# A change to a kernel

A Trainium2 kernel in raw Bass. Each change is traced through the code before it is run; then its result is given, and at the end why.

## The inputs

From the reference program:

~~~python
kernel_name = 'mk_gnn_resnorm_d2_gnn_r8_2656a6'
~~~

The reference program's inputs, by name, type and shape:

~~~text
x: float32 [12500, 32]
src: int32 [200000]
dst: int32 [200000]
edge_attr_3: float32 [200000, 3]
edge_weight: float32 [200000]
L1_gnn_w1: float32 [1, 64]
L1_gnn_b1: float32 [64]
L1_gnn_w2: float32 [64, 384]
L1_gnn_b2: float32 [384]
~~~

## The kernel

This version passes the check below. Parts that the changes do not touch are left out, as marked.

~~~python
import math
from contextlib import ExitStack
import concourse.bass as bass
from concourse import mybir
F32 = mybir.dt.float32
BF16 = mybir.dt.bfloat16
I32 = mybir.dt.int32
ALU = mybir.AluOpType
ACT = mybir.ActivationFunctionType
AX = mybir.AxisListType
P = 128
E = 200000
N = 12500
D = 32
MUL = 8
H = 64
RD = 6 * MUL * MUL
T = 16
COLS = 1568
BATCHES = COLS // T
PAIRS = BATCHES // 2
NPP = 98
SG = 3
SIZES = (3, 3, 3, 3, 2, 2)
GROUPS = len(SIZES)
FIRST = [sum(SIZES[:g]) for g in range(GROUPS)]
NC = 7
# ... lines 28 to 36 stand in the diff
SPAN_PAIRS = PAIRS // SPANS
SENTINEL = P * NPP
EPS = 1e-5
SPARE = P * NPP + 1
RC = NPP
# ... lines 42 to 54 left out
    def mark(self, ins):
        ins.then_inc(self.sem, 1)
        self.n += 1
    def settle(self):
        self.eng.wait_ge(self.sem, self.base + self.n)
def build_program(nc, x, src, dst, edge_attr, edge_weight, w1, b1, w2, b2, out):
    with ExitStack() as ctx:
        def sb(name, shape, dt=F32):
            return ctx.enter_context(nc.sbuf_tensor(name, shape, dt))
        def sem(name):
            return ctx.enter_context(nc.semaphore(name))
        def pair(name):
# ... lines 67 to 76 left out
        src_all = sb("src_all", [P, COLS + 2 * DEEP * T], I32)
        dst_i = sb("dst_i", [P, COLS], I32)
# ... lines 79 to 100 left out
        deg = sb("deg", [P, NPP])
        ones = sb("ones", [P, NPP])
        has_edge = sb("has_edge", [P, NPP])
        inv_deg = sb("inv_deg", [P, NPP])
        pos = sb("pos", [P, NPP], I32)
# ... lines 106 to 114 stand in the diff
        wtmp = sb("wtmp", [P, MUL * MUL])
        w1_col = sb("w1_col", [H, 1])
        b1_col = sb("b1_col", [H, 1])
        idx = [sb(f"idx{k}", [P, T], I32) for k in range(2)]
        idx_deep = [sb(f"idx_deep{q}", [P, DEEP * T], I32) for q in range(2)]
# ... lines 120 to 129 left out
        hid = [sb(f"hid{k}", [P, T * P]) for k in range(2)]
        halves = [room.rearrange("p (v t o) -> p v t o", t=T, o=D) for room in
                  (unit[:, :, :].rearrange("p t c -> p (t c)")[:, 0:T * D * MUL], x_room[:, :])]
        ngot = [room[:, 0:NPP // 2 * D].rearrange("p (c j f) -> p c j f", j=NC, f=D) for room in hid]
        nout = [sb(f"nout{k}", [P, NC, D]) for k in range(2)]
        pick = [sb(f"pick{k}", [P, NC, P]) for k in range(2)]
        got_deep = ([got[k][:, :, :] for k in range(2)]
                    + [room[k][:, :, :, :, :].rearrange("p t a b v -> p t (a b v)") for room in (f_along, f_across) for k in range(2)]
# ... lines 138 to 158 left out
        chunk6 = hid[0][:, 0:RC * 6].rearrange("p (t c) -> p t c", c=6)
        heads6 = sb("heads6", [P, 6])
        wt_out = [sb(f"wt_out{k}", [P, P]) for k in range(2)]
        prod = [sb(f"prod{k}", [P, 4, D // MUL, 2 * MUL, MUL]) for k in range(2)]
        sq = prod[0][:, :, :, :, :].rearrange("p a b c d -> p (a b c d)")
        part = sb("part", [P, 3, T, 3, MUL])
        back = sb("back", [P, 3, T, 3, MUL])
        span_room = x1_sb[:, :, :].rearrange("p j f -> p (j f)")
# ... lines 167 to 176 stand in the diff
        nsq = prod[1][:, :, :, :, :].rearrange("p a b c d -> p (a b c d)")[:, 0:NC * D].rearrange("p (j f) -> p j f", f=D)
        mean = sb("mean", [P, NC])
# ... lines 179 to 189 stand in the diff
        loaded_attr = sem("loaded_attr")
        loaded_w = sem("loaded_w")
        loaded_x = sem("loaded_x")
        loaded_net = sem("loaded_net")
        consts_made = sem("consts_made")
        pool_step = sem("pool_step")
        pool_go = sem("pool_go")
        dve_step = sem("dve_step")
# ... lines 198 to 204 left out
        w_stored = pair("w_stored")
# ... lines 206 to 209 left out
        hot_ready = sem("hot_ready")
# ... lines 211 to 215 left out
        found_ready = sem("found_ready")
        selected = sem("selected")
# ... lines 218 to 221 left out
        got1_landed = [sem(f"got1_landed_{k}") for k in range(DEEP)]
# ... lines 223 to 226 left out
        runs_stored = pair("runs_stored")
        hid_loaded = pair("hid_loaded")
        hid_ready = sem("hid_ready")
        frame_loaded = pair("frame_loaded")
        got2_landed = pair("got2_landed")
# ... lines 232 to 241 left out
        frame_b_loaded = pair("frame_b_loaded")
# ... lines 243 to 251 left out
        nout_stored = [pair(f"nout_stored{k}") for k in range(2)]
# ... lines 253 to 276 left out
        def spread(ap, axis, n):
            a = ap.unsqueeze(axis)
            shape = list(a.shape)
            shape[axis] = n
            return a.to_broadcast(shape)
        def load_nodes_or_edges(eng, tile, flat, per, done):
# ... lines 283 to 286 left out
            eng.dma_start(tile[LAST:P, 0:rest], flat[LAST * per:].unsqueeze(0)).then_inc(done, 16)
# ... lines 288 to 291 left out
        def _(sp):
            sp.wait_ge(pads_set, 2)
            load_nodes_or_edges(sp, dst_i, dst, COLS, loaded_dst)
            sp.dma_start(next_i[0:LAST - 1, :], dst[COLS:LAST * COLS].rearrange("(p t) -> p t", t=COLS)[:, 0:2]
                         ).then_inc(next_loaded, 16)
            sp.dma_start(next_i[LAST - 1:LAST, :], dst[LAST * COLS:LAST * COLS + 2].unsqueeze(0)
                         ).then_inc(next_loaded, 16)
            sp.wait_ge(pads_set, 3)
            load_nodes_or_edges(sp, src_all, src, COLS, loaded_src)
# ... lines 301 to 307 left out
            sp.dma_start(w2_sb[H:H + 1, :], b2.unsqueeze(0)).then_inc(loaded_net, 16)
            sp.dma_start(w1_col[:, :], w1.rearrange("a h -> h a")).then_inc(loaded_net, 16)
            sp.dma_start(b1_col[:, :], b1.unsqueeze(1)).then_inc(loaded_net, 16)
            with sp.If(unsorted(sp)):
# ... lines 312 to 318 left out
                with sp.Fori(0, COLS // RC) as c:
                    sp.wait_ge(u_chunk_free, c + 1)
                    sp.dma_start(chunk6.rearrange("p t c -> p (t c)"),
                                 sorted_d.rearrange("(p t) c -> p (t c)", p=P)[:, bass.ds(c * (RC * 6), RC * 6)]
# ... lines 323 to 331 left out
            def layer0(i):
                for k in range(2):
                    b = 2 * i + k
                    sp.wait_ge(runs_turned, b + 1)
                    sp.dma_start(run_rows[0][:, bass.ds(b * (T * D), T * D)],
# ... lines 337 to 342 left out
            def nodes0(i):
                for k in range(2):
                    c = 2 * i + k
                    sp.wait_ge(nout_ready[0], c + 1)
                    sp.dma_start(x1_rows[:, bass.ds(c * (NC * D), NC * D)],
# ... lines 348 to 351 left out
            def back_frame(b, k):
                if not isinstance(b, int) or b > 1:
                    sp.wait_ge(back_ready, b - 1)
                sp.dma_start(frame_b[k][:, :, :, :].rearrange("p t c a -> p (t c a)"),
                             frame_rows[:, bass.ds(b * (T * 9), T * 9)]).then_inc(frame_b_loaded[k], 16)
            def store_runs2(b, k):
                sp.wait_ge(runs_turned, BATCHES + b + 1)
                sp.dma_start(run_rows[1][:, bass.ds(b * (T * D), T * D)],
                             runs_t[k][:, :, :].rearrange("p t f -> p (t f)")).then_inc(runs_stored[k], 16)
            def layer1(i):
                for k in range(2):
                    b = 2 * i + k
                    if not isinstance(b, int) or b > 1:
# ... lines 365 to 371 left out
                    sp.dma_start(hid[k][0:H, :],
                                 weight_t[bass.ds(b * T, T), :].rearrange("t p -> (t p)").partition_broadcast(H)
                                 ).then_inc(hid_loaded[k], 16)
                    sp.dma_start(frame[k][:, :, :, :].rearrange("p t c a -> p (t c a)"),
                                 frame_rows[:, bass.ds(b * (T * 9), T * 9)]).then_inc(frame_loaded[k], 16)
                    if not isinstance(b, int) or b > 0:
                        back_frame(b - 1, 1 - k)
                    if not isinstance(b, int) or b > 2:
# ... lines 380 to 382 left out
            with sp.Fori(2, PAIRS) as i:
                layer1(i)
            back_frame(BATCHES - 1, 1)
            for b in range(BATCHES - 3, BATCHES):
                store_runs2(b, b % 2)
            out_rows = out.rearrange("n f -> (n f)")[0:LAST * NPP * D].rearrange("(p j) -> p j", p=LAST)
            def nodes1(i):
                for k in range(2):
                    c = 2 * i + k
                    sp.wait_ge(nout_ready[1], c + 1)
                    for lo, hi in ((0, 112), (112, LAST)):
                        sp.dma_start(out_rows[lo:hi, bass.ds(c * (NC * D), NC * D)],
# ... lines 395 to 398 left out
            sp.dma_start(out[LAST * NPP:N, :].rearrange("n f -> (n f)").unsqueeze(0),
# ... lines 400 to 404 left out
        def _(pool):
# ... lines 406 to 410 left out
            pool.iota(node_i[:, :], pattern=[[1, NPP]], base=0, channel_multiplier=NPP).then_inc(consts_made, 1)
# ... lines 412 to 415 left out
            pool.iota(first_i[:, :], pattern=[[NPP, P]], base=0, channel_multiplier=0).then_inc(consts_made, 1)
            pool.iota(block_row_i[:, :], pattern=[[P, BL]], base=0, channel_multiplier=1).then_inc(consts_made, 1)
            pool.iota(spare_i[:, :], pattern=[[0, 1]], base=SPARE, channel_multiplier=1).then_inc(consts_made, 1)
            with pool.If(unsorted(pool)):
                pool.wait_ge(u_start_stored, 32)
                with pool.Fori(0, COLS) as t:
                    pool.wait_ge(u_column, t + 1)
                    pool.sem_inc(u_pool, 1)
                    pool.indirect_dma_start(first_free[:, :], None, start_d,
                                            bass.IndirectOffsetOnAxis(ap=col_i[:, :], axis=0)
# ... lines 426 to 428 left out
                    pool.indirect_dma_start(sorted_d, bass.IndirectOffsetOnAxis(ap=place_i[:, :], axis=0),
                                            edge6[:, :], None).then_inc(u_edges_stored, 16)
                    pool.indirect_dma_start(start_d, bass.IndirectOffsetOnAxis(ap=start_i[:, :], axis=0),
                                            next_free[:, :], None).then_inc(u_next_stored, 16)
            def layer0(i, first):
                for q in range(2):
                    pool.wait_ge(idx_deep_ready, 2 * i + q + 1)
# ... lines 436 to 446 stand in the diff
                                                                              axis=0)
                                                    ).then_inc(got1_landed[k], 16)
            layer0(0, True)
            with pool.Fori(1, SPANS) as i:
                layer0(i, False)
            def runs_in_dram(layer):
                pool.wait_ge(runs_stored[0], 16 * PAIRS * (layer + 1))
                pool.wait_ge(runs_stored[1], 16 * PAIRS * (layer + 1))
# ... lines 455 to 457 left out
            def nodes(layer, table):
                for c in range(CHUNKS):
# ... lines 460 to 462 left out
                    for j in range(c * NC, (c + 1) * NC):
                        pool.indirect_dma_start(ngot[c % 2][:, c // 2, j - c * NC, :], None, table,
                                                bass.IndirectOffsetOnAxis(ap=pos[:, j:j + 1], axis=0)
                                                ).then_inc(ngot_landed[c], 16)
# ... lines 467 to 473 stand in the diff
                for k in range(2):
                    b = 2 * i + k
                    pool.wait_ge(idx_ready, b + 1)
                    if rounds > 0:
# ... lines 478 to 480 left out
                    for t in range(T):
# ... lines 482 to 484 left out
                        pool.indirect_dma_start(got[k][:, t, :], None, x1_d,
                                                bass.IndirectOffsetOnAxis(ap=idx[k][:, t:t + 1], axis=0)
# ... lines 487 to 489 left out
            with pool.Fori(1, PAIRS) as i:
# ... lines 491 to 493 left out
            pool.wait_ge(radial_ready, GROUPS * BATCHES)
# ... lines 495 to 497 left out
        def _(act):
            for c in range((COLS + P - 1) // P):
# ... lines 500 to 503 left out
                act.copy(wt_out[c % 2][0:w, :], ps_m[0:w, c % 2, 0:P]).then_inc(w_copied, 1)
            def spread_masks(b, k, done):
                act.copy(masks[k][:, :, 1:T],
                         spread(same[:, bass.ds(b * T + 1, T - 1)], 1, D)).then_inc(done, 1)
            def turn_runs(k, done):
                act.copy(runs_t[k][:, :, :], runs[k][:, :, :].rearrange("p f t -> p t f")
# ... lines 510 to 516 stand in the diff
                if not isinstance(b, int) or pairs_before > 0:
                    act.wait_ge(runs_stored[k], 16 * pairs_before)
                turn_runs(k, runs_turned)
            def layer0(i, first):
                for j in range(2 * DEEP):
                    b, k, q = 2 * DEEP * i + j, j % 2, j // DEEP
# ... lines 523 to 529 stand in the diff
                    else:
                        turn0(b - 1, 1 - k, DEEP * i + (j - 1) // 2)
                    if j % DEEP == DEEP - 1:
                        act.copy(idx_deep[q][:, :], src_all[:, bass.ds((2 * i + q + 2) * (DEEP * T), DEEP * T)]
                                 ).then_inc(idx_deep_ready, 1)
# ... lines 535 to 539 left out
            turn0(BATCHES - 1, 1, PAIRS - 1)
# ... lines 541 to 547 left out
            def masks2(b, k):
                if not isinstance(b, int) or b > 1:
                    act.wait_ge(scanned, BATCHES + b - 1)
                spread_masks(b, k, masks2_ready)
            def carry_and_turn(b, k):
                act.wait_ge(scanned, BATCHES + b + 1)
                if not isinstance(b, int) or b > 1:
                    act.wait_ge(runs_stored[k], 8 * (2 * PAIRS + b - k))
                else:
                    act.wait_ge(runs_stored[k], 16 * PAIRS)
                turn_runs(k, runs_turned)
            def relu(k, loads):
                act.wait_ge(hid_loaded[k], 16 * loads)
                act.activation(hid[k][0:H, :], hid[k][0:H, :], ACT.Relu, bias=b1_col[:, :],
                               scale=w1_col[:, :]).then_inc(hid_ready, 1)
            def layer1(i, last=False):
                for k in range(2):
                    b = 2 * i + k
                    if not isinstance(b, int) or b > 1:
                        masks2(b - 2, k)
                    act.wait_ge(got2_landed[k], 16 * T * (i + 1))
                    if not isinstance(b, int) or b > 1:
                        act.wait_ge(multiplied, GROUPS * (b - 1))
                    act.copy(f_along[k][:, :, :, 0, :], spread(got[k][:, :, 0:MUL], 2, 2)).then_inc(f0_copied, 1)
                    act.copy(idx[k][:, :], src_all[:, bass.ds((b + 2) * T, T)]).then_inc(idx_ready, 1)
                    act.wait_ge(rotated_in, b + 1)
                    act.copy(f_across[k][:, :, 1, 0, :], f_across[k][:, :, 0, 1, :]).then_inc(turned_copied, 1)
                    act.activation(f_across[k][:, :, 1, 1, :], f_across[k][:, :, 0, 0, :], ACT.Copy,
                                   scale=-1.0).then_inc(turned_copied, 1)
                    if not (last and k == 1):
                        relu(1 - k, i + 1 + k)
                    if not isinstance(b, int) or b > 1:
# ... lines 580 to 584 left out
            with act.Fori(2, PAIRS - 1) as i:
                layer1(i)
            layer1(PAIRS - 1, True)
            for b in (BATCHES - 2, BATCHES - 1):
# ... lines 589 to 592 left out
        def _(pe):
            pe.wait_ge(worse_ready, 1)
            pe.matmul(ps_m[0:1, 0, 0:1], worse[:, :], ones[:, 0:1], start=True, stop=True).then_inc(worse_summed, 1)
            pe.wait_ge(loaded_w, 48)
            pe.wait_ge(consts_made, 6)
            with pe.If(unsorted(pe)):
                pe.wait_ge(u_hot, 1)
                pe.matmul(ps_r[:, 0, 0, 0:NPP], hot_p[1][:, 0, :], hot_p[1][:, 0, 0:NPP], start=True, stop=False,
                          skip_group_check=True).then_inc(u_hot_free, 1)
                with pe.Fori(0, BATCHES) as b:
                    pe.wait_ge(u_hot, b + 2)
                    for t in range(T):
                        mm = pe.matmul(ps_r[:, 0, 0, 0:NPP], hot_p[0][:, t, :], hot_j[0][:, t, :], start=False,
                                       stop=False, skip_group_check=True)
                    mm.then_inc(u_hot_free, 1)
                pe.matmul(ps_r[:, 0, 0, 0:NPP], hot_p[1][:, 0, :], hot_p[1][:, 0, 0:NPP], start=False, stop=True,
                          skip_group_check=True).then_inc(u_hot_free, 1)
                pe.wait_ge(u_local, 1)
                pe.matmul(ps_r[:, 1, 0, 0:1], before_p[:, :], tail[:, 0:1], start=True, stop=True).then_inc(u_base, 1)
                with pe.Fori(0, COLS) as t:
                    pe.wait_ge(u_column, t + 1)
                    pe.matmul(ps_m[:, 1, 0:P], alike[:, :], ident[:, :], start=True, stop=True
# ... lines 615 to 617 left out
            for c in range(turns):
# ... lines 619 to 621 left out
                pe.transpose(ps_m[0:w, c % 2, 0:P], w_sb[:, c * P:c * P + w], ident[:, :]).then_inc(w_turned, 1)
            pe.wait_ge(w_copied, turns)
            counts = ps_r[:, 0, 0, 0:NPP]
            def count(b, k, first, last):
                pe.wait_ge(hot_ready, b + 1)
                for t in range(T):
                    mm = pe.matmul(counts, hot_p[k][:, t, :], hot_j[k][:, t, :],
# ... lines 629 to 649 stand in the diff
                                           start=(a == 0 and n == 0), stop=(a == BL - 1 and n == 2))
                    mm.then_inc(found_ready, 1)
# ... lines 652 to 662 stand in the diff
                layer0(i, False, False)
            layer0(PAIRS - 1, False, True)
            pe.wait_ge(local_ready, 1)
            pe.matmul(ps_r[:, 1, 0, 0:1], before_p[:, :], upto[:, NPP - 1:NPP], start=True, stop=True
                      ).then_inc(base_ready, 1)
            def nodes(i, layer, first):
                for k in range(2):
                    c = 2 * i + k
                    pe.wait_ge(pick_ready[layer], c + 1)
                    if not first:
                        pe.wait_ge(ngot_used[layer], c - 1)
                    for j in range(NC):
                        mm = pe.matmul(ps_m[:, k, j * D:(j + 1) * D], pick[k][:, j, :], tail[:, :],
                                       start=True, stop=True)
                    mm.then_inc(carry_ready[layer], 1)
# ... lines 678 to 681 left out
            def add_halves(b, k, vs):
                if vs[0] == 0:
                    pe.wait_ge(halves_ready, GROUPS * (b + 1))
                    if not isinstance(b, int) or b > 1:
                        pe.wait_ge(scanned, BATCHES + b - 1)
                for v in vs:
                    mm = pe.matmul(terms2[k].rearrange("p o t -> p t o"), ident[:, :], halves[k][:, v, :, :],
                                   start=(v == 0), stop=(v == MUL - 1))
                if vs[-1] == MUL - 1:
                    mm.then_inc(summed, 1)
            def add_last_halves(lo, hi):
                pe.wait_ge(halves_ready, GROUPS * (BATCHES - 1) + (FIRST + [T]).index(hi))
                for v in range(MUL):
                    mm = pe.matmul(terms2[1].rearrange("p o t -> p t o")[:, lo:hi, :], ident[:, :], halves[1][:, v, lo:hi, :],
                                   start=(v == 0), stop=(v == MUL - 1))
                if hi == T:
                    mm.then_inc(summed, 1)
            def add_axes(b, k, back=back):
                pe.wait_ge(back_ready, b + 1)
                for a in range(3):
                    mm = pe.matmul(terms2[k][:, MUL:D, :].rearrange("p (u i) t -> p t i u", i=3), ident[:, :],
                                   back[:, a], start=(a == 0), stop=(a == 2))
                mm.then_inc(axes_summed, 1)
            def radial(b, k, g):
                if not isinstance(b, int) or b > 0 or g > 1:
                    pe.wait_ge(multiplied, GROUPS * b + g - 1)
                for t in range(SIZES[g]):
                    col = (FIRST[g] + t) * P
                    mm = pe.matmul(ps_r[:, g % 2, t, 0:RD], hid[k][:, col:col + P], wc[:, :], start=True, stop=True)
                mm.then_inc(radial_ready, 1)
            def layer1(i):
                for k in range(2):
# ... lines 714 to 717 left out
                    if not isinstance(b, int) or b > 0:
                        add_halves(b - 1, 1 - k, (0, 1, 2))
                    if not isinstance(b, int) or b > 1:
                        add_axes(b - 2, k)
                    radial(b, k, 2)
                    if not isinstance(b, int) or b > 0:
                        add_halves(b - 1, 1 - k, (3, 4))
                    radial(b, k, 3)
                    if not isinstance(b, int) or b > 0:
                        add_halves(b - 1, 1 - k, (5, 6))
                    radial(b, k, 4)
                    if not isinstance(b, int) or b > 0:
# ... lines 730 to 736 left out
            with pe.Fori(2, PAIRS) as i:
                layer1(i)
            pe.wait_ge(scanned, 2 * BATCHES - 2)
            for lo, hi in ((0, FIRST[3]), (FIRST[3], FIRST[5]), (FIRST[5], T)):
                add_last_halves(lo, hi)
            add_axes(BATCHES - 2, 0)
            add_axes(BATCHES - 1, 1, part)
# ... lines 744 to 748 left out
        def _(dve):
            s = Steps(dve, dve_step)
            dve.memset(dst_i[96:P, E_REST:COLS], SENTINEL).then_inc(pads_set, 1)
            dve.memset(next_i[:, :], SENTINEL + 1).then_inc(pads_set, 1)
            dve.memset(src_all[96:P, E_REST:COLS], 0).then_inc(pads_set, 1)
# ... lines 754 to 759 left out
            s.mark(dve.tensor_tensor(rest_f[:, 1:COLS], dst_i[:, 1:COLS], dst_i[:, 0:COLS - 1], ALU.is_lt))
            dve.wait_ge(next_loaded, 32)
            s.mark(dve.tensor_tensor(rest_f[:, 0:1], next_i[:, 0:1], dst_i[:, COLS - 1:COLS], ALU.is_lt))
            s.settle()
            dve.tensor_reduce(worse[:, :], rest_f[:, :], AX.X, ALU.add).then_inc(worse_ready, 1)
            dve.wait_ge(worse_summed, 1)
            dve.tensor_copy(flag[:, :], ps_m[0:1, 0, 0:1]).then_inc(flag_ready, 1)
            s.mark(dve.tensor_copy(dst_f[:, :], dst_i[:, :]))
# ... lines 768 to 771 left out
            s.mark(dve.tensor_copy(block_row[:, :], block_row_i[:, :]))
            dve.tensor_copy(ident_b[:, :], ident[:, :]).then_inc(codes_ready, 1)
            s.settle()
            s.mark(dve.tensor_scalar(iota, first_node[:, :], 1.0 / NPP, None, ALU.mult))
            def split_dst():
                quot, over = inv_len, sq[:, 0:COLS]
                s.mark(dve.tensor_scalar(dst_i[:, :], dst_f[:, :], 0.5 - NPP / 2.0, 1.0 / NPP, ALU.add, ALU.mult))
                s.settle()
                s.mark(dve.tensor_copy(quot[:, :], dst_i[:, :]))
                s.settle()
                s.mark(dve.scalar_tensor_tensor(rest_f[:, :], quot[:, :], -float(NPP), dst_f[:, :], ALU.mult, ALU.add))
                s.settle()
                s.mark(dve.tensor_scalar(over, rest_f[:, :], float(NPP), None, ALU.is_ge))
                s.settle()
                s.mark(dve.tensor_tensor(dst_p[:, :], quot[:, :], over, ALU.add))
                s.mark(dve.scalar_tensor_tensor(dst_j[:, :], over, -float(NPP), rest_f[:, :], ALU.mult, ALU.add))
                s.settle()
            def make_hot(b, k):
                cut = bass.ds(b * T, T)
                s.mark(dve.tensor_tensor(hot_p[k][:, :, :], spread(iota, 1, T),
                                         spread(dst_p[:, cut], 2, P), ALU.is_equal))
                return dve.tensor_tensor(hot_j[k][:, :, :], spread(iota[:, 0:NPP], 1, T),
                                         spread(dst_j[:, cut], 2, NPP), ALU.is_equal)
# ... lines 795 to 801 left out
            def sort_edges():
# ... lines 803 to 810 left out
                rounds(BATCHES, 1, count_batch)
                dve.wait_ge(u_hot_free, BATCHES + 2)
                s.mark(dve.tensor_copy(deg[:, :], ps_r[:, 0, 0, 0:NPP]))
# ... lines 814 to 818 left out
                s.mark(dve.tensor_copy(below[:, :], ps_r[:, 1, 0, 0:1]))
# ... lines 820 to 825 left out
                def place_column(t):
                    one = bass.ds(t, 1)
                    s.mark(dve.tensor_scalar(col_f[:, :], dst_f[:, one], 0.0, None, ALU.add))
                    s.mark(dve.tensor_scalar(edge6[:, 0:1], src_all[:, one], 0.0, None, ALU.add))
                    s.mark(dve.tensor_scalar(edge6[:, 1:2], dst_f[:, one], 0.0, None, ALU.add))
                    s.mark(dve.tensor_scalar(edge6[:, 2:3], w_sb[:, one], 0.0, None, ALU.add))
                    s.mark(dve.tensor_scalar(edge6[:, 3:6], unit[:, one, :].rearrange("p a c -> p (a c)"), 0.0, None,
# ... lines 833 to 835 left out
                    dve.tensor_copy(alike[:, :], col_f[:, 0:1].to_broadcast([P, P])).then_inc(u_column, 1)
                    dve.wait_ge(u_spread, t + 1)
                    s.mark(dve.tensor_scalar(alike[:, :], ps_m[:, 1, 0:P], col_f[:, 0:1], None, ALU.is_equal))
                    s.settle()
                    s.mark(dve.tensor_tensor(later[:, :], alike[:, :], before_p[:, :], ALU.mult))
                    s.mark(dve.tensor_reduce(alike_n[:, :], alike[:, :], AX.X, ALU.add))
                    s.settle()
                    s.mark(dve.tensor_reduce(later_n[:, :], later[:, :], AX.X, ALU.add))
# ... lines 844 to 858 left out
                def take_chunk(c):
                    cut = bass.ds(c * RC, RC)
                    dve.wait_ge(u_chunk, 16 * (c + 1))
                    s.mark(dve.tensor_scalar(src_all[:, cut], chunk6[:, :, 0], 0.0, None, ALU.add))
# ... lines 863 to 879 left out
            for q in range(2):
                dve.tensor_copy(idx_deep[q][:, :], src_all[:, q * DEEP * T:(q + 1) * DEEP * T]).then_inc(idx_deep_ready, 1)
            for k in range(2):
                dve.tensor_copy(idx[k][:, :], src_all[:, k * T:(k + 1) * T]).then_inc(idx_ready, 1)
            s.mark(dve.memset(same[:, 0:1], 0.0))
            dve.wait_ge(loaded_w, 48)
            s.settle()
            dve.tensor_copy(src_all[:, COLS:COLS + 2 * DEEP * T], src_all[:, 0:2 * DEEP * T]).then_inc(edges_ready, 1)
            dve.tensor_tensor(same[:, 1:COLS], dst_f[:, 1:COLS], dst_f[:, 0:COLS - 1], ALU.is_equal
# ... lines 889 to 900 stand in the diff
                    s.settle()
                    s.mark(dve.tensor_scalar(whole, node_f, 0.5 - size / 2.0, 1.0 / size, ALU.add, ALU.mult))
                    s.settle()
                    s.mark(dve.tensor_copy(quot, whole))
                    s.settle()
                    s.mark(dve.scalar_tensor_tensor(left, quot, -float(size), node_f, ALU.mult, ALU.add))
                    s.settle()
                    s.mark(dve.tensor_scalar(over, left, float(size), None, ALU.is_ge))
                    s.settle()
                    s.mark(dve.tensor_tensor(quot, quot, over, ALU.add))
                    s.mark(dve.scalar_tensor_tensor(node_f, over, -float(size), left, ALU.mult, ALU.add))
                    s.settle()
                    dve.tensor_scalar(high, quot, 1.0 if size == NPP else float(P), None, ALU.mult).then_inc(codes_ready, 1)
                dve.tensor_copy(l, node_f).then_inc(codes_ready, 1)
# ... lines 915 to 920 left out
            for c in range(4):
# ... lines 922 to 926 left out
                ins = dve.tensor_reduce(inv_len[:, c * step:(c + 1) * step], v, AX.X, ALU.add)
# ... lines 928 to 948 left out
            s.mark(dve.tensor_tensor(unit[:, :, :], unit[:, :, :], spread(inv_len[:, :], 2, 3), ALU.mult))
            s.settle()
            def split_x():
                x_blocks = x_sb[:, :, :].rearrange("p (a l) f -> p a f l", l=LN)
                hi, mid, lo, left = (room.rearrange("p (a f l) -> p a f l", a=BL, f=D) for room in parts + [span_room])
                dve.wait_ge(loaded_x, 48)
                dve.wait_ge(w_copied, (COLS + P - 1) // P)
                dve.tensor_copy(hi, x_blocks).then_inc(parts_ready, 1)
                dve.wait_ge(parts_ready, 1)
                s.mark(dve.tensor_tensor(left, x_blocks, hi, ALU.subtract))
                s.settle()
# ... lines 960 to 982 stand in the diff
                    dve.wait_ge(frame_stored, 16 * n)
                cut = unit[:, n * SPAN:(n + 1) * SPAN, :]
                n0, n1, n2 = (cut[:, :, c] for c in (1, 2, 0))
                f = frame_s
# ... lines 987 to 1014 left out
            def scan(b, k):
                carry(b, k, terms0[k])
                scan_terms(k, terms0[k])
            def carry(b, k, added):
                s.mark(dve.scalar_tensor_tensor(added[:, :, 0], runs[1 - k][:, :, T - 1], same[:, bass.ds(b * T, 1)],
# ... lines 1020 to 1024 left out
                                       added.rearrange("p f t -> p (f t)"),
                                       0.0, ALU.mult, ALU.add).then_inc(scanned, 1)
            def layer0(i, first):
                for k in range(2):
                    b = 2 * i + k
# ... lines 1030 to 1042 stand in the diff
                    scan(b, k)
            def loop(body, count, peeled=1):
                s.base, s.n = s.base + s.n, 0
                for i in range(peeled):
                    body(i, i == 0)
# ... lines 1048 to 1057 left out
            make_hot_s(0, 0)
# ... lines 1059 to 1069 left out
            dve.wait_ge(hot_counted, BATCHES)
            s.mark(dve.tensor_copy(deg[:, :], ps_r[:, 0, 0, 0:NPP]))
# ... lines 1072 to 1075 left out
            s.mark(dve.tensor_copy(below[:, :], ps_r[:, 1, 0, 0:1]))
# ... lines 1077 to 1079 left out
            s.mark(dve.tensor_tensor(goes_on[:, :], dst_f[:, COLS - 1:COLS], next_first[:, 0:1], ALU.is_equal))
# ... lines 1081 to 1098 left out
            def nodes(layer):
                weight = (inv_deg, has_edge)[layer]
                old = (x_sb, x1_sb)[layer]
                def chunks():
                    for c in range(CHUNKS):
                        i, k = c // 2, c % 2
                        cut = slice(c * NC, (c + 1) * NC)
                        dve.tensor_tensor(pick[k][:, :, :], spread(first_node[:, :], 1, NC),
                                          spread(goes_on_j[:, cut], 2, P), ALU.is_equal
# ... lines 1108 to 1113 left out
                        dve.tensor_tensor(o, ngot[k][:, i, :, :],
                                          ps_m[:, k, 0:NC * D].rearrange("p (j f) -> p j f", f=D), ALU.add
                                          ).then_inc(ngot_used[layer], 1)
                        dve.wait_ge(ngot_used[layer], c + 1)
                        s.mark(dve.tensor_tensor(o, o, spread(weight[:, cut], 2, D), ALU.mult))
# ... lines 1119 to 1121 left out
                        s.mark(dve.tensor_reduce(mean[:, :], o, AX.X, ALU.add))
# ... lines 1123 to 1125 left out
                        s.mark(dve.tensor_tensor(o, o, spread(mean[:, :], 2, D), ALU.add))
# ... lines 1127 to 1129 left out
                        s.mark(dve.tensor_reduce(var[k][:, :], nsq[:, :, :], AX.X, ALU.add))
# ... lines 1131 to 1136 left out
                        s.mark(dve.tensor_tensor(o, o, spread(rstd[:, :], 2, D), ALU.mult))
                        s.settle()
                        dve.tensor_scalar(x1_sb[:, cut, :], o, 0.0, None, ALU.add).then_inc(nout_ready[layer], 1)
                dve.wait_ge(scanned, BATCHES * (layer + 1))
# ... lines 1141 to 1146 left out
            for k in range(2):
                s.mark(dve.memset(hid[k][H:P, :], 0.0))
            s.settle()
            for k in range(2):
                dve.memset(hid[k][H:H + 1, :], 1.0).then_inc(hid_padded, 1)
            def turn_back(b, k, back=back, shared=True):
                dve.wait_ge(summed, b + 1)
                if isinstance(b, int):
# ... lines 1155 to 1166 left out
            def halve(b, k, g):
# ... lines 1168 to 1172 left out
                dve.tensor_tensor(halves[k][:, :, FIRST[g]:FIRST[g] + size, :].rearrange("p v t (b u) -> p (t b) v u", u=MUL),
                                  prod[q][:, 0:size, :, 0:MUL, :].rearrange("p t b v u -> p (t b) v u"),
                                  prod[q][:, 0:size, :, MUL:2 * MUL, :].rearrange("p t b v u -> p (t b) v u"), ALU.add).then_inc(halves_ready, 1)
            def scan2(b, k):
                dve.wait_ge(axes_summed, b + 1)
                dve.wait_ge(masks2_ready, b + 1)
                dve.wait_ge(runs_turned, BATCHES + b - 1)
                dve.wait_ge(scanned, BATCHES + b)
# ... lines 1181 to 1248 left out
~~~

## The check

Each version is built for the chip and then run in the instruction-level simulator with its race detector on. The run must end, and the outputs must be finite and agree with the reference within bounds. A version can fail by a data race, a semaphore race, a deadlock, NaN or inf, wrong values, a read of memory that it has not written, or a refusal by the build. The simulator fills memory that was never written with NaN and refuses most reads of bytes that still belong to an earlier tile.

## Change 1, to the kernel above

~~~diff
--- before.py
+++ after.py
@@ -28,9 +28,13 @@
 CHUNKS = NPP // NC
 SPANS = 7
 DEEP = 7
-GT = 3
-DT = T - GT
-FIRST_OF = [DT * g // GT for g in range(GT)]
+FOUND = (3, 4)
+FETCHED = tuple(T - n for n in FOUND)
+FOUND_PAIR = sum(FOUND)
+FETCHED_PAIR = sum(FETCHED)
+ALL_FOUND = FOUND_PAIR * PAIRS
+GT = max(FOUND)
+WAITS_AT = (0, 4, 8)
 BL = 7
 LN = NPP // BL
 SPAN = COLS // SPANS
@@ -106,9 +110,9 @@
         ident_b = sb("ident_b", [P, P], BF16)
         block_row_i = sb("block_row_i", [P, BL], I32)
         block_row = sb("block_row", [P, BL])
-        code_a = sb("code_a", [P, (BATCHES + 1) * GT], BF16)
-        code_r = sb("code_r", [P, (BATCHES + 1) * GT], BF16)
-        code_l = sb("code_l", [P, (BATCHES + 1) * GT], BF16)
+        code_a = sb("code_a", [P, ALL_FOUND + GT], BF16)
+        code_r = sb("code_r", [P, ALL_FOUND + GT], BF16)
+        code_l = sb("code_l", [P, ALL_FOUND + GT], BF16)
         hot_l = sb("hot_l", [P, GT, LN])
         w2_sb = sb("w2_sb", [P, RD])
         wc = sb("wc", [P, RD])
@@ -167,10 +171,11 @@
         frame_s = span_room[:, 0:SPAN * 9].rearrange("p (t c a) -> p t c a", c=3, a=3)
         small = span_room[:, SPAN * 9:SPAN * 14].rearrange("p (c t) -> p c t", t=SPAN)
         parts = [room[:, :].bitcast(BF16) for room in (rest_f, inv_len, w_sb)]
-        hot_s = [room[:, 0:GT * BL * P // 2].bitcast(BF16).rearrange("p (g a e) -> p g a e", g=GT, a=BL) for room in hid]
+        hot_s = [hid[k][:, 0:FOUND[k] * BL * P // 2].bitcast(BF16).rearrange("p (g a e) -> p g a e", g=FOUND[k], a=BL)
+                 for k in range(2)]
         chosen = prod[0][:, :, :, :, :].rearrange("p a b c d -> p (a b c d)")[:, 0:GT * LN * D].rearrange(
             "p (g f l) -> p g f l", g=GT, l=LN)
-        split_room = [prod[1][:, :, :, :, :].rearrange("p a b c d -> p (a b c d)")[:, n * GT * BATCHES:(n + 1) * GT * BATCHES]
+        split_room = [prod[1][:, :, :, :, :].rearrange("p a b c d -> p (a b c d)")[:, n * ALL_FOUND:(n + 1) * ALL_FOUND]
                       for n in range(4)]
         below = sb("below", [P, 1])
         tail = sb("tail", [P, D])
@@ -179,11 +184,11 @@
         rstd = sb("rstd", [P, NC])
         ps_r = ctx.enter_context(nc.psum_tensor("ps_r", [P, 2, 3, 512], F32))
         ps_m = ctx.enter_context(nc.psum_tensor("ps_m", [P, 2, 512], F32))
-        iota = ps_r[:, 1, 1, 0:P]
+        iota = ps_r[:, 0, 0, P:2 * P]
         terms0 = [bank.rearrange("p (f t) -> p f t", t=T) for bank in (ps_r[:, 0, 1, :], ps_m[:, 0, :])]
         terms2 = [ps_m[:, k, :].rearrange("p (f t) -> p f t", t=T) for k in range(2)]
         rows = ps_r[:, 0, 2, 0:GT * P]
-        found = [bank[:, 0:LN * D] for bank in (ps_r[:, 1, 0, :], ps_r[:, 1, 2, :], ps_m[:, 1, :])]
+        found = [bank[:, 0:LN * D] for bank in (ps_r[:, 1, 0, :], ps_r[:, 1, 2, :], ps_m[:, 1, :], ps_r[:, 1, 1, :])]
         pads_set = sem("pads_set")
         loaded_src = sem("loaded_src")
         loaded_dst = sem("loaded_dst")
@@ -436,11 +441,13 @@
                     for k in range(DEEP):
                         if not (first and q == 0):
                             pool.wait_ge(terms1_ready, DEEP * (2 * i + q - 1) + k + 1)
-                            pool.wait_ge(got1_landed[k], 16 * DT * (2 * i + q))
+                            pool.wait_ge(got1_landed[k], 16 * (FETCHED_PAIR * i + q * FETCHED[k % 2]))
                         pool.sem_inc(pool_go, 1)
-                        for t in range(DT):
-                            if t in FIRST_OF and not (first and q == 0 and k == 0):
-                                pool.wait_ge(found_ready, GT * (DEEP * (2 * i + q) + k - 1) + FIRST_OF.index(t) + 1)
+                        pair, odd = DEEP * i + (DEEP * q + k) // 2, (DEEP * q + k) % 2
+                        found_earlier = FOUND_PAIR * pair - (0 if odd else FOUND[1])
+                        for t in range(FETCHED[odd]):
+                            if t in WAITS_AT and not (first and q == 0 and k == 0):
+                                pool.wait_ge(found_ready, found_earlier + WAITS_AT.index(t) + 1)
                                 pool.sem_inc(pool_go, 1)
                             pool.indirect_dma_start(got_deep[k][:, t, :], None, x,
                                                     bass.IndirectOffsetOnAxis(ap=idx_deep[q][:, k * T + t:k * T + t + 1],
@@ -467,7 +474,7 @@
             runs_in_dram(0)
             pool.wait_ge(pos_ready, 1)
             pool.wait_ge(terms1_ready, BATCHES)
-            pool.wait_ge(found_ready, GT * BATCHES)
+            pool.wait_ge(found_ready, ALL_FOUND)
             pool.sem_inc(pool_go, 1)
             nodes(0, run1_d)
             def layer1(i, rounds):
@@ -510,7 +517,8 @@
                          ).then_inc(done, 1)
             def take_terms(landed, slot, k):
                 act.wait_ge(got1_landed[slot], landed)
-                act.copy(terms0[k][:, :, 0:DT], got_deep[slot][:, 0:DT, :].rearrange("p t f -> p f t")
+                n = FETCHED[k]
+                act.copy(terms0[k][:, :, 0:n], got_deep[slot][:, 0:n, :].rearrange("p t f -> p f t")
                          ).then_inc(terms1_ready, 1)
             def turn0(b, k, pairs_before):
                 act.wait_ge(scanned, b + 1)
@@ -523,7 +531,7 @@
                     if not (first and j < 2):
                         act.wait_ge(scanned, b - 1)
                     spread_masks(b, k, masks1_ready)
-                    take_terms(16 * DT * (2 * i + q + 1), j % DEEP, k)
+                    take_terms(16 * (FETCHED_PAIR * i + (FETCHED_PAIR if q else FETCHED[k])), j % DEEP, k)
                     if first and j == 0:
                         act.wait_ge(lensq_ready, 1)
                         act.activation(inv_len[:, :], inv_len[:, :], ACT.Sqrt).then_inc(len_ready, 1)
@@ -629,21 +637,24 @@
                                    start=(first and t == 0), stop=(last and t == T - 1),
                                    skip_group_check=True)
                 mm.then_inc(hot_counted, 1)
-            def spread_codes(b):
+            def spread_codes(i, k):
+                b = 2 * i + k
                 if not isinstance(b, int) or b > 0:
                     pe.wait_ge(hot_s_ready, b)
-                for g in range(GT):
-                    one = bass.ds(b * GT + g, 1)
+                for g in range(FOUND[k]):
+                    one = bass.ds(i * FOUND_PAIR + k * FOUND[0] + g, 1)
                     pe.matmul(rows[:, g * P:(g + 1) * P], code_a[:, one].to_broadcast([P, P]), ident_b[:, :],
                               start=True, stop=False)
                     mm = pe.matmul(rows[:, g * P:(g + 1) * P], code_r[:, one].to_broadcast([P, P]), ident_b[:, :],
                                    start=False, stop=True)
                 mm.then_inc(rows_ready, 1)
-            def find(b, k):
+            def find(i, k):
+                b = 2 * i + k
+                selected_earlier = FOUND_PAIR * i - (0 if k else FOUND[1])
                 pe.wait_ge(hot_s_ready, b + 1)
-                for g in range(GT):
-                    if not isinstance(b, int) or b > 0:
-                        pe.wait_ge(selected, GT * (b - 1) + g + 1)
+                for g in range(FOUND[k]):
+                    if (not isinstance(b, int) or b > 0) and g < FOUND[1 - k]:
+                        pe.wait_ge(selected, selected_earlier + g + 1)
                     for a in range(BL):
                         for n, part in enumerate(parts):
                             mm = pe.matmul(found[g], hot_s[k][:, g, a, :], part[:, a * LN * D:(a + 1) * LN * D],
@@ -652,11 +663,11 @@
             def layer0(i, first, last):
                 for k in range(2):
                     b = 2 * i + k
-                    spread_codes(b + 1)
-                    find(b, k)
+                    spread_codes(i + k, 1 - k)
+                    find(i, k)
                     count(b, k, first and k == 0, last and k == 1)
             pe.wait_ge(codes_ready, 4)
-            spread_codes(0)
+            spread_codes(0, 0)
             pe.wait_ge(parts_ready, 3)
             layer0(0, True, False)
             with pe.Fori(1, PAIRS - 1) as i:
@@ -889,12 +900,13 @@
                               ).then_inc(same_ready, 1)
             split_dst()
             def split_src():
-                node_f, quot, left, over = (room.rearrange("p (b g) -> p b g", g=GT) for room in split_room)
-                cols = src_all[:, 0:COLS].rearrange("p (b t) -> p b t", t=T)[:, :, DT:T]
-                whole = dst_i[:, 0:GT * BATCHES].rearrange("p (b g) -> p b g", g=GT)
-                last = slice(GT * BATCHES, GT * (BATCHES + 1))
-                a128, r, l = (code[:, 0:GT * BATCHES].rearrange("p (b g) -> p b g", g=GT) for code in (code_a, code_r, code_l))
-                s.mark(dve.tensor_copy(node_f, cols))
+                node_f, quot, left, over = split_room
+                whole = dst_i[:, 0:ALL_FOUND]
+                last = slice(ALL_FOUND, ALL_FOUND + GT)
+                a128, r, l = (code[:, 0:ALL_FOUND] for code in (code_a, code_r, code_l))
+                for k in range(2):
+                    s.mark(dve.tensor_copy(node_f.rearrange("p (i g) -> p i g", g=FOUND_PAIR)[:, :, k * FOUND[0]:k * FOUND[0] + FOUND[k]],
+                                           src_all[:, 0:COLS].rearrange("p (i k t) -> p i k t", k=2, t=T)[:, :, k, FETCHED[k]:T]))
                 for code in (code_a, code_r, code_l):
                     s.mark(dve.memset(code[:, last], 0.0))
                 for size, high in ((NPP, r), (LN, a128)):
@@ -960,23 +972,25 @@
                 dve.tensor_copy(mid, left).then_inc(parts_ready, 1)
                 dve.wait_ge(parts_ready, 2)
                 dve.tensor_tensor(lo, left, mid, ALU.subtract).then_inc(parts_ready, 1)
-            def make_hot_s(b, k):
+            def make_hot_s(i, k):
+                b, n = 2 * i + k, FOUND[k]
                 if not isinstance(b, int) or b > 1:
-                    dve.wait_ge(found_ready, GT * (b - 1))
+                    dve.wait_ge(found_ready, FOUND_PAIR * i - (0 if k else FOUND[1]))
                 dve.wait_ge(rows_ready, b + 1)
                 dve.tensor_tensor(hot_s[k].rearrange("p g a e -> p a g e"),
-                                  spread(rows.rearrange("p (g e) -> p g e", g=GT), 1, BL),
-                                  block_row[:, :].unsqueeze(2).unsqueeze(3).to_broadcast([P, BL, GT, P]),
+                                  spread(rows[:, 0:n * P].rearrange("p (g e) -> p g e", g=n), 1, BL),
+                                  block_row[:, :].unsqueeze(2).unsqueeze(3).to_broadcast([P, BL, n, P]),
                                   ALU.is_equal).then_inc(hot_s_ready, 1)
-            def select(b, k):
-                for g in range(GT):
-                    dve.wait_ge(found_ready, GT * b + g + 1)
+            def select(i, k):
+                b, n, found_earlier = 2 * i + k, FOUND[k], FOUND_PAIR * i + k * FOUND[0]
+                for g in range(n):
+                    dve.wait_ge(found_ready, found_earlier + g + 1)
                     dve.tensor_tensor(chosen[:, g], found[g].rearrange("p (f l) -> p f l", f=D),
                                       spread(hot_l[:, g, :], 1, D), ALU.mult).then_inc(selected, 1)
-                dve.wait_ge(selected, GT * (b + 1))
+                dve.wait_ge(selected, found_earlier + n)
                 dve.wait_ge(terms1_ready, b + 1)
-                s.mark(dve.tensor_reduce(terms0[k][:, :, DT:T].rearrange("p f g -> p g f"),
-                                         chosen, AX.X, ALU.add))
+                s.mark(dve.tensor_reduce(terms0[k][:, :, T - n:T].rearrange("p f g -> p g f"),
+                                         chosen[:, 0:n], AX.X, ALU.add))
                 s.settle()
             def make_frames(n):
                 if n > 0:
@@ -1030,13 +1044,14 @@
                     if not first:
                         dve.wait_ge(hot_counted, b - 1)
                     make_hot(b, k).then_inc(hot_ready, 1)
-                    s.mark(dve.tensor_tensor(hot_l[:, :, :], spread(iota[:, 0:LN], 1, GT),
-                                             spread(code_l[:, bass.ds(b * GT, GT)], 2, LN), ALU.is_equal))
-                    make_hot_s(b + 1, 1 - k)
+                    n = FOUND[k]
+                    s.mark(dve.tensor_tensor(hot_l[:, 0:n, :], spread(iota[:, 0:LN], 1, n),
+                                             spread(code_l[:, bass.ds(i * FOUND_PAIR + k * FOUND[0], n)], 2, LN), ALU.is_equal))
+                    make_hot_s(i + k, 1 - k)
                     s.settle()
                     if not (first and k == 0):
                         dve.wait_ge(scanned, b)
-                    select(b, k)
+                    select(i, k)
                     dve.wait_ge(masks1_ready, b + 1)
                     if not first:
                         dve.wait_ge(runs_turned, b - 1)
~~~

### Trace

1. The diff, in order.
 - Constants: FOUND=(3,4), FETCHED=(13,12), FOUND_PAIR=7, FETCHED_PAIR=25, ALL_FOUND=7*49=343, GT=4, WAITS_AT=(0,4,8).
 - `code_a/r/l` become 347 columns wide.
 - `hot_s`, `chosen` and `split_room` are resized inside `hid` and `prod`.
 - `iota` moves from `ps_r[:, 1, 1, 0:P]` to `ps_r[:, 0, 0, P:2 * P]`; `found` gains `ps_r[:, 1, 1, :]`.
 - Pool: the `got1_landed` and `found_ready` waits and the fetch count change. ACT: the `take_terms` width and count change.
 - PE: `spread_codes`, `find` and `layer0` take (i, k).
 - DVE: `split_src`, `make_hot_s`, `select` and `hot_l` follow the new counts.

2. Sizes. `hot_s[1]` takes 4*7*128/2 = 1792 words of the 2048 in `hid[1]`. `chosen` is 4*14*32 = 1792 of the 4*4*16*8 = 2048 in `prod[0]`. `split_room` ends at 4*343 = 1372 of 2048. `rows` is 512 fp32, exactly one bank, and `found[3]` is 448. `code_*` grow from 99*3 = 297 to 347 columns of bf16, 100 bytes each, and `hot_l` by 56 bytes. All views fit.

3. Codes. Does batch b read its own codes? `split_src` stores pair i, half k at columns 7i + 3k. PE reads `i * FOUND_PAIR + k * FOUND[0] + g`, and DVE reads the same columns for `hot_l`. `spread_codes(i + k, 1 - k)` gives (0,1), (1,0), (1,1) and so on. At the end it is (49,0), reading columns 343 to 345, and `code[:, last]` clears 343 to 346. Those bytes are written.

4. Fetch counts. For slot k, batch 14i+7q+k has parity k%2 when q=0 and the opposite when q=1. Before (i,1), slot k has landed 25i+FETCHED[k%2], as Pool waits. ACT waits 25i+FETCHED[k] for q=0 and 25i+25 for q=1. With i=0, slot 0 this is 13 then 25; with i=6 it is 163 then 175. Each wait is for the full total of DMA completions, so no partial total meets it.

5. Pool pacing. For batch 1, pair=0, odd=1, and the waits are `found_ready` 1, 2, 3. For batch 2, pair=1, odd=0, earlier=3, and the waits are 4, 5, 6 out of batch 1's 4..7. Batch 97 waits 337..339. Every value is attainable, and the final `ALL_FOUND` is 343, the total of PE increments.

6. Reuse of `found[g]`. Find(0,1) waits for `selected` 1, 2, 3 for g=0..2 and not for g=3. Can g=3 overwrite unread data at batch 3? Its last reader is batch 1's fourth select, increment 7. Batch 3 (i=1, k=1) waits for 8 at g=0, above 7, and DVE issues the selects in order. Closed by `pe.wait_ge(selected, selected_earlier + g + 1)`. For k=0, the waits 7i-3..7i-1 cover the three banks used.

7. Reuse of `hot_s` and `rows`. `make_hot_s(1,0)` is batch 2 and waits for `found_ready` 7-4 = 3, the end of batch 0. Batch 3 waits for 7, the end of batch 1. `rows` is rewritten after `hot_s_ready >= b`, when the previous reader has finished. At the first trip, spread_codes(0,0), make_hot_s(0,0), spread_codes(0,1), find(0,0) finds each wait fed, and no cycle appears.

8. `select` multiplies n banks, waits for `selected` to reach found_earlier+n, and reduces `chosen[:, 0:n]` into `terms0[k][:, :, T-n:T]`. ACT fills 0:T-n and increments `terms1_ready` first. The columns are disjoint and the two writes ordered. For k=1 these are 12..15 against 0..11.

9. `iota`'s new home. The old bank (1,1) had no PE writer in the printed layer0; it now receives `found[3]`, columns 0..447, so the move is necessary. The new columns 128..255 share bank (0,0) with `counts = ps_r[:, 0, 0, 0:NPP]`, columns 0..97. Does a count destroy the data? The PSUM page of the Trainium skill says `first_mm` clears the bits over the bank and not the data, so the values survive.

10. Do two engines meet in that bank? All 128 partitions of bank (0,0) are written by PE in count(b): `mm = pe.matmul(counts, hot_p[k][:, t, :], hot_j[k][:, t, :],`. DVE reads `iota` from it in `make_hot`: `spread(iota, 1, T)` and `spread(iota[:, 0:NPP], 1, T)`, and again for `hot_l`. The question is which wait keeps count(b-1) away from make_hot(b).

11. At DVE trip b the wait is `dve.wait_ge(hot_counted, b - 1)`, skipped in the first pair. It proves counts 0..b-2 complete. With b=10 it asks for 9, so count(0..8) is done and count(9) is not covered. On PE, the order is spread_codes(10), find(9), count(9). DVE trip 9 ended with select(9), which needs only the last `found_ready` of find(9); that increment comes before count(9). The `scanned`, `masks1_ready` and `runs_turned` values come from DVE and ACT and carry no count completion. So count(9)'s 16 matmuls and make_hot(10)'s reads are unordered.

12. First pair: at b=1 there is no `hot_counted` wait at all. count(0) starts once find(0) ends, with `hot_ready` already 1, while DVE performs the last select, the reduce and the scan and then reads `iota` in make_hot(1). The double buffers `hot_p[k]` intend exactly this overlap. The `hot_l` read at trip b also follows the `hot_ready` increment that releases count(b), and no wait separates them: find(b) was released by `hot_s_ready` from trip b-1.

13. Does disjointness of columns excuse it? The skill's PSUM page states that TensorE write with VectorE read on one bank and quadrant collides even at disjoint columns, raising an error with wrong reads. Both accesses span every quadrant. Before the change `iota` lay in a bank not written by PE in the printed loop, so the exposure is new. No printed line closes it.

14. Weighing. Counts, sizes and reuse waits agree. The one fault is the unordered PE write and DVE read in bank (0,0), present from batch 1 onward. Its detection depends on the checker treating a bank as the unit of conflict; the values themselves would be right. The forecast is a data race through a PSUM bank conflict, met in the first layer's loop.

Verdict before the run: it fails with a data race (chance of passing: 30 in 100).

### Result

The version failed with a data race.

~~~text
PsumBankConflict: PSUM bank conflict (core 0): PE WRITE(ps_r) and the earlier DVE READ(ps_r) both use PSUM bank 0, partitions 0-31, and nothing orders them: the earlier instruction is DVE instruction #80 and engine PE is only synchronized with DVE instructions through #79.
Prior Instruction I-5024 : DVE TensorTensor out=[dt.float32@hot_l_set:[[56, 128], [1, 42]]] in=[dt.float32@ps_r_set+128:[[3072, 128], [0, 3], [1, 14]], dt.bfloat16@code_l_set:[[347, 128], [1, 3], [0, 14]]] op=AluOpType.is_equal  update:S[dve_step]++1
Current Instruction I-3719 :  PE Matmult wait:S[hot_ready]>=1 out=[dt.float32@ps_r_set:[[3072, 128], [1, 98]]] in=[dt.bfloat16@hot_j0_set:[[1568, 128], [1, 98]], dt.bfloat16@hot_p0_set:[[2048, 128], [1, 128]]] start_tensor_calc=True stop_tensor_calc=False tile_size=(128, 128) tile_position=(0, 0) 
~~~

## Trying a fix

Steps 10 to 12 found this fault. DVE instruction #80 reads `iota` at `ps_r_set+128` for `hot_l`; PE's first count matmul, waiting for `hot_ready` 1, writes `ps_r` bank 0 and knows DVE only through #79. Sharing bank (0,0) is the slip; `iota` needs room outside PE's banks, and the printed PSUM layout leaves none.

~~~diff
--- before.py
+++ after.py
@@ -185,5 +185,5 @@
         ps_r = ctx.enter_context(nc.psum_tensor("ps_r", [P, 2, 3, 512], F32))
         ps_m = ctx.enter_context(nc.psum_tensor("ps_m", [P, 2, 512], F32))
-        iota = ps_r[:, 0, 0, P:2 * P]
+        iota = prod[1][:, :, :, :, :].rearrange("p a b c d -> p (a b c d)")[:, 15 * P:16 * P]
         terms0 = [bank.rearrange("p (f t) -> p f t", t=T) for bank in (ps_r[:, 0, 1, :], ps_m[:, 0, :])]
         terms2 = [ps_m[:, k, :].rearrange("p (f t) -> p f t", t=T) for k in range(2)]
~~~

Columns 1920 to 2047 of `prod[1]` lie past `split_room`, which ends at 1372, and past `nsq`, which ends at 224. Every printed reader and the writer of `iota` is DVE, so PE no longer meets it, and SBUF use does not grow. Layer 1 comes after its last use. The risk is a left-out write to that tail before then, or a counting fault hidden behind the first conflict; both look unlikely. Chance of passing: 85 in 100.

The patched version passed the check.

The pass confirms that moving `iota` off PE's PSUM bank cures the fault; the patched version was not run on a chip. The 3 and 4 found terms, the fourth bank and the overlap of counting with selecting all stay; 128 spare columns of `prod[1]` are spent.

## Why change 1 failed

The rule is the check's: a PE write and a DVE read of one PSUM bank on the same partitions must be ordered, whatever columns they use. The message names bank 0, partitions 0-31, which is one quadrant. Before the change `iota` stood in `ps_r[:, 1, 1, :]`, which no printed layer0 matmul wrote, so its reads needed no wait against `count`.

On a chip the PSUM page says such a pair, when it overlaps, raises `PSUM_COLLISION` even at disjoint columns and mostly spoils the reads. Overlap in time was not run.

The trace in hindsight. The forecast was right. Step 12 decided it, with the `hot_l` read that follows the `hot_ready` increment. Steps 10 and 11 followed another pair, `make_hot(b)` against `count(b-1)`, equally unordered but not the one reported.

Step 11, "DVE trip 9 ended with select(9)": it ends with `scan(b, k)`, after the `terms1_ready` and `masks1_ready` waits.

Step 14, "present from batch 1 onward": the message has batch 0, `hot_ready` at 1 and n=3.

Step 14, "the values themselves would be right": on a chip the PSUM page says colliding reads mostly return wrong data.

The doubt whether the checker counts whole banks is settled: columns 0 to 97 and 128 to 141 conflicted. Step 1, "`spread_codes`, `find` and `layer0` take (i, k)": PE's `layer0` keeps `(i, first, last)`; only the other two change their arguments.

To carry over. When a constant in PSUM is moved to free its bank, list every other engine that reads or writes any column of the new bank in a 32-partition quadrant that the constant uses. Then find what orders each of those accesses with each access to the constant, including reads issued after the semaphore increment that releases the other engine.
